# Two convolution blocks with normalisation, decaying scans and an MLP

A Trainium2 kernel in Tile, and a series of changes to it. Each change is traced through the code, then its result is given.

Phase A takes group statistics of `x`, projects it with `W_in` and stores eight rows at a time from `po` into the DRAM tiles `P_d`. Phase B walks blocks of four channels: `load_b` brings a `pin` and a `band` on the sync queue, `conv_b` convolves on the tensor engine, `scan_down` follows in the same step and `scan_up` in the next, `mix_b` fills `mos` one block later, and the sums in `mos` are stored to `M_d`. Phase C reads `M_d` back, normalises and projects with `W_out`, adds the input and stores `X1_d` through the `x1c` tiles; the last phases do the second convolution and the MLP. The phases run under `tc.manual_schedule()`, while Tile supplies the semaphores and makes a tile wait for the release of the slot or bytes that it reuses.

## The inputs

The reference program's inputs, by name, type and shape:

~~~text
x: float32 [8, 96, 96, 192]
L0_conv_W_in: float32 [192, 384]
L0_conv_b_in: float32 [384]
L0_conv_conv_w: float32 [384, 1, 3, 3]
L0_conv_ln_g: float32 [384]
L0_conv_ln_b: float32 [384]
L0_conv_W_out: float32 [384, 192]
L0_conv_b_out: float32 [192]
L1_conv_dw_kernel: float32 [7, 7, 1, 192]
L1_conv_dw_bias: float32 [192]
L1_conv_ln_gamma: float32 [192]
L1_conv_ln_beta: float32 [192]
L1_conv_w0: float32 [192, 768]
L1_conv_b0: float32 [768]
L1_conv_w1: float32 [768, 192]
L1_conv_b1: float32 [192]
L1_conv_gamma: float32 [192]
~~~

## The kernel

This version passes the check below. Parts that the changes do not touch are left out, as marked.

~~~python
from contextlib import ExitStack
import concourse.bass as bass
import concourse.tile as tile
from concourse import mybir
from concourse.masks import make_identity
from concourse._compat import with_exitstack
F32 = mybir.dt.float32
AF = mybir.ActivationFunctionType
ALU = mybir.AluOpType
AX = mybir.AxisListType
PSUM = bass.MemoryType.PSUM
DRAM = bass.MemoryType.DRAM
GROUPS = 32
GN_EPS = 1e-5
DECAY = 0.6
GAIN = 0.4
LN0_EPS = 1e-5
LN1_EPS = 1e-6
def rsqrt_eps(nc, pool, out, var, eps, neg_half, tag):
    rows, n = out.shape
    t = pool.tile([rows, n], F32, tag=tag, name=tag)
    nc.vector.tensor_scalar(t, var, eps, None, ALU.add)
    nc.gpsimd.tensor_tensor(out, t, neg_half[:rows, :n], ALU.pow)
def norm_steps(nc, pool, psum, tag, st, avg, count, neg_half, at_once):
# ... lines 25 to 27 left out
    rb = pool.tile([128, 2], F32, tag="gn_rb", name="gn_rb")
    t = {}
    def bank():
        return psum.tile([128, 512], F32, tag=tag, name="gn_ps")
    def means():
        ms = pool.tile([rows, 128], F32, tag="gn_ms", name="gn_ms")
# ... lines 34 to 39 left out
    def take_means():
        ps = t["ps"]
        t["gm"] = gm = pool.tile([rows, n], F32, tag="gn_gm", name="gn_gm")
        nc.vector.tensor_scalar(gm, ps[:rows, :n], 1.0 / sub, None, ALU.mult)
        t["mean"] = mean = pool.tile([128, 1], F32, tag="gn_mean", name="gn_mean")
        nc.vector.tensor_scalar(mean, ps[:, n : n + 1], -1.0 / sub, None, ALU.mult)
    def squares():
        gm = t["gm"]
        d = pool.tile([rows, n, sub], F32, tag="gn_d", name="gn_d", bufs=1)
# ... lines 49 to 55 left out
        ds = pool.tile([rows, 128], F32, tag="gn_ds", name="gn_ds")
# ... lines 57 to 61 left out
    def take_squares():
        ps = t["ps"]
        t["ve"] = ve = pool.tile([128, 1], F32, tag="gn_ve", name="gn_ve")
        nc.vector.tensor_scalar(ve, ps[:, 0:1], 1.0 / sub, GN_EPS, ALU.mult, ALU.add)
    def powers():
        nc.gpsimd.tensor_tensor(rb[:, 0:1], t["ve"], neg_half[:, 0:1], ALU.pow)
    def shift():
        nc.vector.tensor_tensor(rb[:, 1:2], t["mean"], rb[:, 0:1], ALU.mult)
# ... lines 70 to 74 left out
def conv_blocks_kernel(
    ctx: ExitStack,
    tc: tile.TileContext,
    x: bass.AP,
# ... lines 79 to 95 left out
):
    nc = tc.nc
    B, S, _, D = x.shape
    C = W_in.shape[1]
    EXP = w0.shape[1]
    assert x.shape[2] == S and D == 2 * S and C % 128 == 0 and EXP % 128 == 0
    NC = C // 128
    NE = EXP // 128
    GB = min(4, B)
    NG = B // GB
    L = 2 * S - 1
    GS = D // GROUPS
    by_tile = dict(reuse_waits="tile")
    const = ctx.enter_context(tc.tile_pool(name="const", bufs=1))
    dram = ctx.enter_context(tc.tile_pool(name="dram", bufs=1, space=DRAM))
    RB = 32
    NJ = S // RB
    P_d = [
        [dram.tile([128, RB + 2, GB, NJ, S], F32, name=f"P_{g}_{m}") for m in range(NC)]
        for g in range(NG)
    ]
    CC, WA = 4, 8
    PL_d = dram.tile([2 * CC, WA, NJ, S], F32, name="PL_d")
    CS = 2 * C // 3
    M_d = [dram.tile([S, n, B, S], F32, name=f"M_{n}") for n in (CS, C - CS)]
    PH = 3
    WV = S // PH
    NH = B // 2
    NV = 2
    WQ = WV // NV
    GC = 2 * GS
    NGC = D // GC
    ROWS = S * PH
    X1_d = [
        dram.tile([NH * ROWS + 1, NGC, NV, GC * WQ], F32, name=f"X1_{hf}") for hf in range(2)
    ]
    YG = 5
    Y_d = [
        [
            dram.tile(
                [ROWS, min(YG, GROUPS - g), NH, NV, GS * WQ], F32, name=f"Y_{hf}_{g}"
            )
            for g in range(0, GROUPS, YG)
# ... lines 139 to 141 left out
    ZL = 2 * RB + 2
    Z0_d = dram.tile([C, 3, ZL], F32, name="Z0_d")
    ZB_d = dram.tile([RB + 4, C, 3, RB], F32, name="ZB_d")
    HB = 21
    ZO = PH * (HB - 4)
    ZS = ZO + PH * 7
    ZW = 2 * ZS + 64
    Z1_d = dram.tile([D, PH, ZW + 64], F32, name="Z1_d")
    Z2_d = dram.tile([64, D, ZW], F32, name="Z2_d")
    ident = const.tile([128, 128], F32, name="ident")
    make_identity(nc, ident)
    neg_half = const.tile([128, 64], F32, name="neg_half")
# ... lines 154 to 159 left out
    SQ = 1.0 - DECAY * DECAY
    KAPPA = 1.0 / (0.25 * GAIN * SQ)
    ab_pool = ExitStack()
    mp = ab_pool.enter_context(tc.tile_pool(name="ab_const", bufs=1, **by_tile))
    mix = mp.tile([128, NJ, 128], F32, name="mix")
    zero = mp.tile([128, GB, S], F32, name="zero")
    nc.gpsimd.memset(zero, 0.0)
    nc.gpsimd.memset(mix, 0.0)
    dec = mp.tile([S, S], F32, name="dec")
    nc.vector.memset(dec, DECAY)
    nc.vector.memset(dec[:, 0:1], 0.0)
    up = mp.tile([S, S], F32, name="up")
    down = mp.tile([S, S], F32, name="down")
# ... lines 173 to 181 left out
    DH = D - 128
# ... lines 183 to 188 left out
    with ExitStack() as ph:
        cp = ph.enter_context(tc.tile_pool(name="a_const", bufs=1, **by_tile))
        xp = ph.enter_context(tc.tile_pool(name="a_x", bufs=6, **by_tile))
        sp = ph.enter_context(tc.tile_pool(name="a_small", bufs=2, **by_tile))
        tp = ph.enter_context(tc.tile_pool(name="a_t", bufs=2, **by_tile))
        op = ph.enter_context(tc.tile_pool(name="a_out", bufs=2, **by_tile))
        zp = ph.enter_context(tc.tile_pool(name="zprep", bufs=1, **by_tile))
        ps_t = ph.enter_context(tc.tile_pool(name="a_ps_t", bufs=2, space=PSUM, **by_tile))
        ps_m = ph.enter_context(tc.tile_pool(name="a_ps_m", bufs=2 * NC, space=PSUM, **by_tile))
        avg = zp.tile([S, 128], F32, name="avg")
        nc.vector.memset(avg, 1.0 / S)
        win = cp.tile([128, 3, C], F32, name="win")
        for p, k, c in spans:
            nc.scalar.dma_start(win[p, k], W_in[c])
        bin_ = zp.tile([128, NC], F32, name="bin_")
        with nc.allow_non_contiguous_dma(reason="one bias per partition"):
            nc.scalar.dma_start(bin_, b_in.rearrange("(m p) -> p m", p=128))
        member = cp.tile([128, 2, GROUPS, GS], F32, name="member")
# ... lines 207 to 212 left out
        k0 = zp.tile([128, NC, 3, 3], F32, name="k0")
        k1 = zp.tile([49, D], F32, name="k1")
        z0 = zp.tile([128, NC, 3, ZL], F32, name="z0")
        z1 = zp.tile([S, 2, PH, ZW + 64], F32, name="z1")
        k1t = zp.tile([S, 2, 7, 7], F32, name="k1t")
        pad = zp.tile([S, D * WV // S], F32, name="pad")
# ... lines 219 to 226 left out
        def spread_kernels():
# ... lines 228 to 232 left out
            kps = ps_t.tile([128, 512], F32, tag="pt", name="kps")
# ... lines 234 to 260 left out
        NK = RB // WA
        xq = {}
        def load_a(n, j):
            b, k = divmod(n, NK)
            if j == 0:
                xq[n] = xp.tile([S, NJ, WA, D], F32, tag="xq", name=f"xq_{n}")
            w = j * RB + k * WA
            nc.sync.dma_start(xq[n][:, j], x[b, :, w : w + WA, :])
        def stats_a(b):
            st = sp.tile([S, GROUPS, NK, 6], F32, tag="gn_st", name="gn_st")
            def step(k, g):
                nc.vector.bn_stats(
                    st[:, g, k],
                    xq[b * NK + k].rearrange("p j w c -> p (j w) c")[:, :, g * GS : (g + 1) * GS],
                )
            last, rb = norm_steps(nc, sp, ps_t, "pt", st, avg, NJ * WA * GS // 2, neg_half, True)
            cols = sp.tile([128, 3, 2], F32, tag="cols", name="cols")
            held = []
            def spread():
                ps = ps_t.tile([128, 512], F32, tag="pt", name="ps_col")
# ... lines 281 to 289 left out
            def keep():
                nc.vector.tensor_copy(cols.rearrange("p k a -> p (k a)"), held[0][:, 0:6])
            bn = [lambda k=k, g=g: step(k, g) for k in range(NK) for g in range(GROUPS)]
            return bn, last + [spread, keep], cols
        def turn(u, cols, xT, k):
            xw = xq[u // NJ][:, u % NJ].rearrange("p (j i) c -> p j (i c)", i=2)
            pt = ps_t.tile([128, WA // 2, S], F32, tag="pt", name="pt")
# ... lines 297 to 305 left out
        def project_full(xT):
            pms = {}
            for m in range(NC):
                for q in range(2):
                    pms[m, q] = ps_m.tile([128, WA // 2, S], F32, tag="pm", name="pm")
# ... lines 311 to 317 left out
            return pms
        def project_rest(xT, pms, po, j):
            for m in range(NC):
                for q in range(2):
# ... lines 322 to 329 left out
            for m in range(NC):
                for q in range(2):
# ... lines 332 to 334 left out
                    else:
                        nc.scalar.activation(
                            dst, pms[m, q], AF.Identity, bias=bias, scale=1.0
                        )
        def store_a(po, b, k):
            at, g = b % GB, b // GB
            final = b == B - 1 and k == NK - 1
            def whole(m, eng):
                eng.dma_start(
                    P_d[g][m][:, k * WA : (k + 1) * WA, at].rearrange("p r j h -> p r (j h)"),
                    po[:, m].rearrange("p r j h -> p r (j h)"),
                )
# ... lines 347 to 363 left out
        def zero_edge(i):
            g, m, e = i // (2 * NC), i // 2 % NC, i % 2
            nc.gpsimd.dma_start(
                P_d[g][m][:, RB + e, :, e * (NJ - 1)], zero
            )
        def fill_mix(i):
            for k, (ck, jk) in enumerate(place[i]):
                for n, (cn, jn) in enumerate(place[i]):
                    if ck == cn < CC - 1:
                        nc.vector.tensor_copy(
                            mix[k * RB : (k + 1) * RB, i, n * RB : (n + 1) * RB],
# ... lines 375 to 384 left out
        def rows_0(kh):
            src = bass.AP(
                tensor=Z0_d.tensor,
                offset=Z0_d.offset + kh * ZL + 1,
                ap=[[3 * ZL, C], [1, RB], [1, RB]],
            )
            nc.sync.dma_start(ZB_d[:RB, :, kh].rearrange("r c o -> c r o"), src)
        def rows_edge(i):
            src = bass.AP(
                tensor=Z0_d.tensor,
                offset=Z0_d.offset + (i % 2) * (RB + 1),
                ap=[[3 * ZL, C], [ZL, 3], [1, RB]],
            )
            nc.sync.dma_start(ZB_d[RB + i], src)
        n_t = S // WA
        n_x = B * NK
        rest = {3: spread_kernels, 4: store_kernels}
        rest |= {5 + i: lambda i=i: zero_edge(i) for i in range(2 * NG * NC)}
        rest |= {17 + i: lambda i=i: fill_mix(i) for i in range(NJ)}
        rest |= {21 + 12 * p: lambda p=p: rows_1(p) for p in range(PH)}
        rest |= {57 + 12 * p: lambda p=p: rows_0(p) for p in range(3)}
        rest |= {84 + i: lambda i=i: rows_edge(i) for i in range(4)}
        share = (11, 11, 10, 16, 16, 16, 16, 16, 16, 0, 0, 0)
        ends = {(9, 0): 1, (10, 0): 1, (10, 1): 2, (11, 0): 2}
        assert n_t == len(share) and sum(share) == NK * GROUPS
        with tc.manual_schedule():
            for n in range(NK):
                for j in range(NJ):
                    load_a(n, j)
            for n in range(NK, 6):
                for j in range(NJ):
                    load_a(n, j)
            load_kernels()
# ... lines 418 to 420 left out
            xT = tp.tile([128, 3, WA // 2, S], F32, tag="xT", name="xT")
            for k in range(3):
                turn(0, cols, xT, k)
            for b in range(B):
                more = b + 1 < B
                for t in range(n_t):
                    u = b * n_t + t
                    n, j = divmod(u - 2, NJ)
                    if j == 0 and n + 6 < n_x:
                        for j in range(NJ):
                            load_a(n + 6, j)
                    if t == 0 and more:
                        bn, last, nxt_cols = stats_a(b + 1)
                    if u in rest:
                        rest[u]()
                    def ahead(n):
                        if more:
                            for _ in range(n):
                                bn.pop(0)()
                    def end(i):
                        if more:
                            for _ in range(ends.get((t, i), 0)):
                                last.pop(0)()
                    cur = xT
                    if t + 1 < n_t or more:
                        to = cols if t + 1 < n_t else nxt_cols
                        xT = tp.tile([128, 3, WA // 2, S], F32, tag="xT", name="xT")
                        turn_next = lambda k: turn(u + 1, to, xT, k)
                    else:
                        turn_next = lambda k: None
                    k, j = divmod(t, NJ)
                    if j == 0:
                        po = op.tile([128, NC, WA, NJ, S], F32, tag="po", name="po")
# ... lines 454 to 457 left out
                    turn_next(2)
                    project_rest(cur, pms, po, j)
                    end(1)
                    ahead(share[t] - share[t] // 2)
                    turn_next(1)
                    if j == NJ - 1:
                        late_a = store_a(po, b, k)
                if more:
                    cols = nxt_cols
    NI = len(place)
    gn_pool = ExitStack()
    gp = gn_pool.enter_context(tc.tile_pool(name="gn", bufs=1, side="right", **by_tile))
    pre = gp.tile([128, 2 * GS, ZW], F32, tag="band", name="c_pre")
# ... lines 471 to 476 left out
    def load_pre():
        nc.gpsimd.memset(mean_w, 1.0 / C)
        nc.sync.dma_start(wo, W_out.rearrange("(m p) d -> p m d", p=128))
        with nc.allow_non_contiguous_dma(reason="one value per partition"):
            nc.sync.dma_start(gb[:, 0], ln_g.rearrange("(m p) -> p m", p=128))
            nc.sync.dma_start(gb[:, 1], ln_b.rearrange("(m p) -> p m", p=128))
        nc.sync.dma_start(bo, b_out.partition_broadcast(128))
    def spread_pre():
        for m in range(NC):
            nc.gpsimd.tensor_copy(lnb[:, m], gb[:, 1, m : m + 1].to_broadcast([128, 128]))
    with ExitStack() as ph:
        bp_ = ph.enter_context(tc.tile_pool(name="b_in", bufs=4, **by_tile))
        wp = ph.enter_context(tc.tile_pool(name="b_work", bufs=6, **by_tile))
        op = ph.enter_context(tc.tile_pool(name="b_out", bufs=3, **by_tile))
        ps_c = ph.enter_context(tc.tile_pool(name="b_ps_c", bufs=1, space=PSUM, **by_tile))
        ps_l = ph.enter_context(tc.tile_pool(name="b_ps_l", bufs=4, space=PSUM, **by_tile))
        ps_a = ph.enter_context(tc.tile_pool(name="b_ps_a", bufs=2, space=PSUM, **by_tile))
        decay = ps_c.tile([128, B, S], F32, name="decay")
        nc.vector.memset(decay, DECAY)
        nc.vector.memset(decay[:, :, 0:1], 0.0)
        decay_f = decay.rearrange("p b h -> p (b h)")
        tiles_b, bands_b = {}, {}
        def tile_b(k):
            tiles_b[k] = bp_.tile(
                [128, CC, GB, NJ, S], F32, tag=f"pin{k // 2 % 2}", name=f"pin_{k}", bufs=2
            )
        def tile_band_b(k):
            return bp_.tile([128, CC, 3, RB], F32, tag="band", name=f"band0_{k}")
        def load_band_b(k):
            c = slice(k * CC, (k + 1) * CC)
            if k not in bands_b:
                bands_b[k] = tile_band_b(k)
            for g in range(NG):
                p = g * 64
                nc.sync.dma_start(
                    bands_b[k][p : p + RB + 4].rearrange("p c t o -> p (c t o)"),
                    ZB_d[:, c].rearrange("r c t o -> r (c t o)"),
                )
        def load_pin_b(k, g, last=False):
            if k not in tiles_b:
                tile_b(k)
            m, c = divmod(k * CC, 128)
            c = slice(c, c + CC)
            pin, p = tiles_b[k], g * 64
            def part(lo, hi, b=slice(0, GB), j=slice(0, NJ)):
                nc.sync.dma_start(
                    pin[p + lo : p + hi, :, b, j].rearrange("p c b j h -> p c (b j h)"),
                    P_d[g][m][c, lo:hi, b, j].rearrange("c r b j h -> r c (b j h)"),
                )
            if last:
                part(0, RB - WA)
                part(RB - WA, RB, slice(0, GB - 1))
                part(RB, RB + 1, slice(0, GB - 1))
                part(RB, RB + 1, slice(GB - 1, GB), slice(0, 1))
            else:
                part(0, RB)
                part(RB, RB + 1)
            part(RB + 1, RB + 2)
        def last_pin_b(k, eng):
            pin, p = tiles_b[k], (NG - 1) * 64
            c = slice(k * CC, (k + 1) * CC)
            eng.dma_start(
                pin[p + RB - WA : p + RB, :, GB - 1].rearrange("p c j h -> p c (j h)"),
                PL_d[c].rearrange("c r j h -> r c (j h)"),
            )
            eng.dma_start(
                pin[p + RB : p + RB + 1, :, GB - 1, 1:].rearrange("p c j h -> p c (j h)"),
                PL_d[c, WA - 1 :, : NJ - 1].rearrange("c o j h -> o c (j h)"),
            )
        def load_b(k):
            for g in range(NG):
                load_pin_b(k, g)
            load_band_b(k)
            return bands_b[k], tiles_b[k]
        def conv_b(band, pin, i, last):
            pls = [ps_l.tile([128, GB, S], F32, tag="pl", name="pl") for _ in range(NG)]
            for n, kh in enumerate((1, 0, 2)):
                lo, hi = max(0, 1 - kh), S - max(0, kh - 1)
                for at, (c, j) in enumerate(place[i]):
                    for g in range(NG):
                        rows = slice(g * 64, g * 64 + RB + 2)
                        nc.tensor.matmul(
                            pls[g][at * RB : (at + 1) * RB, :, lo:hi],
                            band[rows, c, kh, :],
                            pin[rows, c, :, NJ - 1 - j, lo + kh - 1 : hi + kh - 1],
                            start=(n == 0),
                            stop=(n == 2),
                        )
            loc = wp.tile([128, NG, GB * S], F32, tag="loc", name="loc")
            for g in range(NG):
                nc.scalar.copy(loc[:, g], pls[g].rearrange("p b h -> p (b h)"))
            at = slice(i * RB, (i + 1) * RB)
            for g in range(NG):
                nc.scalar.copy(last[at, g], pls[g][at].rearrange("p b h -> p (b h)"))
            return loc
        def mix_b(loc, last, mo, i):
            for q in range(NG):
                pa = ps_a.tile([128, GB * S], F32, tag="pa", name="pa")
                for n, (c, j) in enumerate(place[i]):
                    at = slice(n * RB, (n + 1) * RB)
                    if c < CC - 1:
                        nc.tensor.matmul(pa[at], mix[:, i, at], loc[:, q], start=True, stop=True)
                    else:
# ... lines 580 to 585 left out
        def scan_down(loc):
            z = wp.tile([128, NG, GB * S], F32, tag="z", name="z")
            zf = z.rearrange("p q n -> p (q n)")
            nc.vector.tensor_tensor_scan(
                zf, decay_f, loc.rearrange("p q n -> p (q n)"), 0.0, ALU.mult, ALU.add
            )
            ends = zf.rearrange("p (b h) -> p b h", h=S)[:, :, S - 1]
            nc.gpsimd.tensor_scalar(ends, ends, 1.0 / SQ, None, ALU.mult)
            return z
        def scan_up(z):
            zr = z.rearrange("p q n -> p (q n)")[:, ::-1]
            nc.vector.tensor_tensor_scan(zr, decay_f, zr, 0.0, ALU.mult, ALU.add)
        def store_steps(mo, o, i, engs=(nc.gpsimd,)):
            m, lo = divmod(o * 2 * CC, CS)
            runs, steps = [], []
            for at, (c, j) in enumerate(place[i]):
                if runs and runs[-1][1] == c:
                    runs[-1][3] += 1
                else:
                    runs.append([at, c, j, 1])
            for at, c, j, n in runs:
                eng = engs[len(steps) % len(engs)]
                steps.append(
                    lambda eng=eng, at=at, c=c, j=j, n=n: eng.dma_start(
                        M_d[m][
                            j * RB : (j + n) * RB, lo + c : lo + 2 * CC : CC
                        ].rearrange("w c b h -> w c (b h)"),
                        mo[at * RB : (at + n) * RB, :, i].rearrange("p k q n -> p k (q n)"),
                    )
                )
            return steps
        n_k = C // CC
        with tc.manual_schedule():
            tile_b(2)
            bands_b[0] = tile_band_b(0)
            for g in range(NG):
                for k in range(2):
                    load_pin_b(k, g, g == NG - 1)
            for k in range(2):
                load_band_b(k)
            nc.sync.dma_start(
                PL_d.rearrange("c r j h -> c (r j h)"),
                po[: 2 * CC, 0].rearrange("c r j h -> c (r j h)"),
            )
            last_pin_b(0, nc.sync)
            last_pin_b(1, nc.scalar)
            for step in late_a[:2]:
                step()
            loads = [(bands_b[k], tiles_b[k]) for k in range(2)] + [load_b(2)]
            for step in late_a[2:]:
                step()
            locs, lasts, zs, mos, todo = {}, {}, {}, {}, []
            def add(k, i):
                m = mos[k // 2][:, k % 2, i].rearrange("p q (j n) -> p q j n", j=3)
                z = zs.pop((k, i)).rearrange("p q (n j) -> p q j n", j=3)
                eng = nc.vector if k == n_k - 1 else nc.gpsimd
                eng.tensor_tensor(m, m, z, ALU.add)
            up_next = None
            late_b = []
            for n in range(NI * (n_k + 1)):
                k, i = divmod(n, NI)
                z = None
                if (k, i) == (n_k - 6, 0):
                    load_pre()
                if (k, i) == (n_k - 4, 0):
                    spread_pre()
                if k < n_k:
                    if i == 0:
                        band, pin = loads.pop(0)
                        if k + 3 < n_k:
                            loads.append(load_b(k + 3))
                        lasts[k] = wp.tile(
                            [S, NG, GB * S], F32, tag="last", name="last", bufs=3
                        )
                    locs[k, i] = conv_b(band, pin, i, lasts[k])
                    z = zs[k, i] = scan_down(locs[k, i])
                if up_next is not None:
                    scan_up(up_next)
                up_next = z
                for _ in range(2):
                    if todo:
                        todo.pop(0)()
                if k:
                    k -= 1
                    if i == 0 and k % 2 == 0:
                        mos[k // 2] = op.tile(
# ... lines 672 to 674 left out
                    add(k, i)
                    if k == n_k - 1:
                        assert not todo
                        late_b += store_steps(mos[k // 2], k // 2, i, (nc.scalar,))
                    elif k % 2 and i == NI - 1:
                        for i in range(NI):
                            engs = (nc.sync if k == n_k - 3 else nc.gpsimd,)
                            todo += store_steps(mos[k // 2], k // 2, i, engs)
    ab_pool.close()
    cp = ctx.enter_context(tc.tile_pool(name="e_const", bufs=1, **by_tile))
    w0w = cp.tile([128, 2, EXP], F32, name="w0w")
    w1g = cp.tile([128, NE, D], F32, name="w1g")
    b0g = cp.tile([128, NE], F32, name="b0g")
    b1g = cp.tile([128, D], F32, name="b1g")
    NI = D // GC
    dwb = cp.tile([128, NI, GS], F32, name="dwb")
    aff = cp.tile([128, 2, 2], F32, name="aff")
    def load_weights():
        steps = []
        own = 5 * GS
        for part in range(8):
            k, q = divmod(part, 4)
# ... lines 697 to 737 left out
    NT = 3
    HG = HB - 6
    NB = 2 * NT
    KB = HB * PH
    assert (NB - 1) * HG + HB == S
    early = ctx.enter_context(tc.tile_pool(name="d_early", bufs=1, **by_tile))
    s1 = early.tile([128, 2, NH, 2, GROUPS], F32, name="s1")
# ... lines 745 to 748 left out
    def load_raw(n, t, eng=None):
# ... lines 750 to 758 left out
        raw = pool.tile([128, NH, NV, GC, WQ], F32, tag="raw", name="raw", bufs=bufs)
# ... lines 760 to 773 left out
    def load_band(n, eng=None):
        i = todo[n][1]
        pool = early if n >= N1 else (early, gp, d_pools[1])[n % 3]
        bands[n] = band = pool.tile([128, GC, ZW], F32, tag="band", name="band1")
# ... lines 778 to 782 left out
    def make_xin(n):
        pool = d_pools[0 if n >= N1 else n % 2]
        xins[n] = pool.tile([128, NT, NH, GC, WV], F32, tag="xin", name="xin")
# ... lines 786 to 799 left out
        def spread():
            g, band = i % 2, bands[n]
            nc.vector.tensor_copy(
                band[(1 - g) * 64 : (2 - g) * 64], band[g * 64 : (g + 1) * 64]
            )
# ... lines 805 to 810 left out
    blk = gp.tile([128, 128], F32, name="blk")
    pick = gp.tile([128, NH, 128], F32, name="pick")
    lsc = gp.tile([128, D], F32, name="lsc")
    sts = {}
    def norm_c(hf, bank):
# ... lines 816 to 818 left out
        rb = gp.tile([128, 2, GROUPS], F32, tag="gn_rb", name="gn_rb")
        t = {}
        def means():
            t["in"] = ms = gp.tile([128, GROUPS], F32, tag="gn_ms", name="gn_ms")
            nc.vector.tensor_reduce(ms, sv[:, :, :, 1], AX.X, ALU.add)
        def total():
            t["ps"] = bank()
            nc.tensor.matmul(t["ps"][:, :GROUPS], blk, t["in"], start=True, stop=True)
        def squares():
            total()
            t["gm"] = gm = gp.tile([128, GROUPS], F32, tag="gn_gm", name="gn_gm")
            nc.vector.tensor_scalar(gm, t["ps"][:, :GROUPS], 1.0 / sub, None, ALU.mult)
            d = gp.tile([128, GROUPS, sub], F32, tag="gn_d", name="gn_d")
# ... lines 832 to 841 left out
            t["in"] = ds = gp.tile([128, GROUPS], F32, tag="gn_ds", name="gn_ds")
            nc.vector.tensor_reduce(ds, d, AX.X, ALU.add)
        def powers():
            total()
            ve = gp.tile([128, GROUPS], F32, tag="gn_ve", name="gn_ve")
            nc.vector.tensor_scalar(
                ve, t["ps"][:, :GROUPS], 1.0 / sub, GN_EPS, ALU.mult, ALU.add
            )
            nc.gpsimd.tensor_tensor(rb[:, 0], ve, neg_half[:, :GROUPS], ALU.pow)
        def shift():
            nc.vector.scalar_tensor_tensor(
                rb[:, 1], t["gm"], -1.0, rb[:, 0], ALU.mult, ALU.mult
            )
# ... lines 855 to 869 left out
        return [means, squares, powers, shift, spread]
    with ExitStack() as ph:
        cp = ph.enter_context(tc.tile_pool(name="c_const", bufs=1, **by_tile))
        xp = ph.enter_context(tc.tile_pool(name="c_x", bufs=2, **by_tile))
        ip = ph.enter_context(tc.tile_pool(name="c_in", bufs=4, **by_tile))
        sp = ph.enter_context(tc.tile_pool(name="c_small", bufs=2, **by_tile))
        ps_s = ph.enter_context(tc.tile_pool(name="c_ps_s", bufs=1, space=PSUM, **by_tile))
        ps_t = ph.enter_context(tc.tile_pool(name="c_ps_t", bufs=3, space=PSUM, **by_tile))
        ps_o = ph.enter_context(tc.tile_pool(name="c_ps_o", bufs=4, space=PSUM, **by_tile))
        NJ3 = 3
        QH = S // NJ3
        wc = cp.tile([128, NC, D + 1], F32, name="wc")
        cst = cp.tile([128, D], F32, name="cst")
        def make_wc(stores):
            ps = ps_s.tile([128, 512], F32, tag="gn_ps", name="ps_w")
            nc.gpsimd.memset(wc[:, :, D:], 1.0 / C)
            for m in range(NC):
                nc.scalar.activation(
                    wc[:, m, :D], wo[:, m], AF.Identity, scale=gb[:, 0, m : m + 1]
                )
            for step in stores:
                step()
            for lo, lhs, rhs in ((D, lnb, wo), (0, None, wc)):
                for m in range(NC):
                    nc.tensor.matmul(
                        ps[:, lo : lo + D],
                        mean_w if lhs is None else lhs[:, m],
                        rhs[:, m, :D],
                        start=(m == 0),
                        stop=(m == NC - 1),
                    )
            for m in range(NC):
                nc.vector.tensor_tensor(wc[:, m, :D], wc[:, m, :D], ps[:, :D], ALU.subtract)
            nc.vector.tensor_tensor(cst, bo, ps[:, D : 2 * D], ALU.add)
            nc.gpsimd.memset(blk, 0.0)
            for b in range(NH):
                q = slice(b * QH, (b + 1) * QH)
                nc.gpsimd.memset(blk[q, q], 1.0 / QH)
                nc.gpsimd.tensor_copy(
                    pick[:, b], ident[:, b * QH : b * QH + 1].to_broadcast([128, 128])
                )
        M_f = [m.rearrange("w c b h -> w c (b h)") for m in M_d]
        x_f = x.rearrange("b h w c -> (b h) w c")
        def place_c(u):
            hf, n = divmod(u, ROWS // NJ3)
            return (hf, *divmod(n, WV))
        mts, xrs = {}, {}
        def load_m(u, k):
            hf, p, v = place_c(u)
            w = v * PH + p
            if u not in mts:
                mts[u] = ip.tile([128, NC, NH * S], F32, tag="mt", name="mt")
            m = (slice(0, CS // 128), slice(CS // 128, NC))[k]
            nc.sync.dma_start(
                mts[u][:, m],
                M_f[k][S - 1 - w, :, hf * NH * S : (hf + 1) * NH * S].rearrange(
                    "(m c) n -> c m n", c=128
                ),
            )
        def load_x(u):
            hf, p, v = place_c(u)
            w = v * PH + p
            xrs[u] = ip.tile([128, NJ3, D], F32, tag="xr", name="xr", bufs=5)
            nc.sync.dma_start(
                xrs[u],
                x_f[hf * NH * S : (hf + 1) * NH * S, w].rearrange("(i j) c -> i j c", j=NJ3),
            )
        def load_c(u):
            for k in range(2):
                load_m(u, k)
            load_x(u)
        def turn_c(mt, pt, j, ms):
            for m in ms:
                nc.tensor.transpose(
                    pt[:, m * 128 : (m + 1) * 128], mt[:, m, j * 128 : (j + 1) * 128], ident
                )
        def project_c(mt, po, j, ms):
            for m in ms:
                nc.tensor.matmul(
                    po,
                    mt[:, m, j * 128 : (j + 1) * 128],
                    wc[:, m],
# ... lines 952 to 954 left out
        def tile_pt():
            return ps_t.tile([128, C], F32, tag="pt", name="pt")
        def tile_po():
            pa = ps_o.tile([128, 2, D + 1], F32, tag="po", name="po")
            pb = ps_o.tile([128, 2, D + 1], F32, tag="po", name="po")
            return [pa[:, 0], pa[:, 1], pb[:, 0]]
        def square_c(pt, po, var, j):
            mean = sp.tile([128, 1], F32, tag="mean", name="mean", bufs=4)
            nc.scalar.copy(mean, po[:, D:])
            sq = sp.tile([128, C], F32, tag="sq", name="sq", bufs=1)
            nc.scalar.activation(
                sq, pt, AF.Square, bias=mean, scale=-1.0, accum_out=var[:, j : j + 1]
            )
        def scale_c(var):
            ve = sp.tile([128, NJ3], F32, tag="ve", name="ve")
            nc.vector.tensor_scalar(ve, var, 1.0 / C, LN0_EPS * KAPPA**2, ALU.mult, ALU.add)
            rs = sp.tile([128, NJ3], F32, tag="rs", name="rs")
            nc.gpsimd.tensor_tensor(rs, ve, neg_half[:, :NJ3], ALU.pow)
            return rs
        def finish_c(x1c, v, pos, rs, xr):
            for j in range(NJ3):
                nc.vector.scalar_tensor_tensor(
                    x1c[:, j, :, v],
                    pos[j][:, :D],
                    rs[:, j : j + 1],
                    xr[:, j],
                    ALU.mult,
                    ALU.add,
                )
        def group_steps(x1c, n):
            hf, n = divmod(n, n_s)
            if n == 0:
                sts[hf] = gp.tile([128, GROUPS, n_s, 6], F32, tag="gn_st", name="gn_st")
            st = sts[hf]
            def step(g):
                nc.vector.bn_stats(
                    st[:, g, n],
                    x1c[:, :, g * GS : (g + 1) * GS].rearrange("p j c v -> p j (c v)"),
                )
            bn = [lambda g=g: step(g) for g in range(GROUPS)]
            steps = [bn[j : j + 3] for j in range(0, len(bn), 3)]
            if (hf, n) == (0, n_s - 1):
                bank = lambda: ps_s.tile([128, 512], F32, tag="gn_ps", name="gn_ps")
                steps += [[f] for f in norm_c(0, bank)]
            return steps
        NX = 4
        def store_c(x1c, n, j, q):
            hf, n = divmod(n, n_s)
            p, a = divmod(n, NV)
            r = j * PH + p
            k = slice(q * NGC // NX, (q + 1) * NGC // NX)
            nc.sync.dma_start(
                X1_d[hf][r : r + 127 * NJ3 * PH + 1 : NJ3 * PH, k, a],
                x1c[:, j].rearrange("i (g c) v -> i g (c v)", c=GC)[:, k],
            )
        n_u = 2 * PH * WV
        held = x1c = None
        steps, stores, first_d = [], [], []
        with tc.manual_schedule():
            for u in range(3):
                load_m(u, 0)
            make_wc(late_b)
            for u in range(3):
                load_m(u, 1)
                load_x(u)
            pos_c = {u: tile_po() for u in range(2)}
            pts_c = {j: tile_pt() for j in range(NJ3)}
            for j in range(NJ3):
                turn_c(mts[0], pts_c[j], j, range(NC - 1))
            for u in range(2):
                for j in range(0, NJ3, 2):
                    project_c(mts[u], pos_c[u][j], j, range(NC - 1))
            weights = load_weights()
            for u in range(n_u + 1):
                if weights and u >= 8:
                    with nc.allow_non_contiguous_dma(reason="one value per partition"):
                        nc.scalar.dma_start(*weights.pop(0))
# ... lines 1032 to 1035 left out
                if u == n_u - 36:
                    early_d = [lambda: load_band(0)]
                    early_d += [lambda t=t: load_raw(0, t) for t in range(NT)]
                    early_d += [lambda: load_band(1)]
                if u >= n_u - 36 and u % 3 == 0 and early_d:
                    early_d.pop(0)()
                if u == n_u - 14:
# ... lines 1043 to 1045 left out
                if u >= n_u - 14:
                    for step in first_d[:3]:
                        step()
                    del first_d[:3]
                if held is not None:
                    rs = scale_c(held[1])
                if u < n_u:
                    mt, xr = mts.pop(u), xrs.pop(u)
                    nc.gpsimd.tensor_tensor(
                        xr, xr, cst.unsqueeze(1).to_broadcast([128, NJ3, D]), ALU.add
                    )
                    var = sp.tile([128, NJ3], F32, tag="var", name="var")
                    ms = [range(NC - 1 if u in pos_c and j != 1 else 0, NC) for j in range(NJ3)]
                    pos = pos_c.pop(u) if u in pos_c else tile_po()
                    for j in range(NJ3):
                        pt = pts_c.pop(j) if j in pts_c else tile_pt()
                        turn_c(mt, pt, j, range(0 if u else NC - 1, NC))
# ... lines 1063 to 1067 left out
                if held is not None:
                    n, v = divmod(u - 1, WQ)
                    if v == 0:
                        x1c = xp.tile([128, NJ3, D, WQ], F32, tag="x1c", name="x1c")
                    finish_c(x1c, v, held[0], rs, held[2])
                    if v == WQ - 1:
                        steps += group_steps(x1c, n)
                        stores += [
                            lambda x=x1c, n=n, j=j, q=q: store_c(x, n, j, q)
                            for j in range(NJ3)
                            for q in range(NX)
                        ]
# ... lines 1080 to 1086 left out
    WE = 8
    NJ3 = 3
    per = WQ // WE
    n_y = 2 * PH * NV * NJ3
    n_u = n_y * per
    NP = WE // 2
    CK = 32
    HV = WE // 2
    ya, yb, rs_, yTs, gs, hps = {}, {}, {}, {}, {}, {}
    out_f = out.rearrange("b h w c -> (b h) w c")
    ip = ctx.enter_context(tc.tile_pool(name="e_in", bufs=2, **by_tile))
    sp = ctx.enter_context(tc.tile_pool(name="e_small", bufs=3, **by_tile))
    ps_h = ctx.enter_context(tc.tile_pool(name="e_ps_h", bufs=6, space=PSUM, **by_tile))
    ps_y = ctx.enter_context(tc.tile_pool(name="d_ps", bufs=2, space=PSUM, **by_tile))
    ring = [0]
    def bank(pool=None):
        if pool is None:
            pool = ps_h if ring[0] % 8 < 6 else ps_y
            ring[0] += 1
        return pool.tile([128, 512], F32, tag="hp", name="hp")
    def make_yo(n):
        po = d_pools[0 if n >= N1 else n % 2]
        yos[n] = po.tile([128, NB, NH * NV, GS, WQ], F32, tag="yo", name="yo")
    def conv_d(n, c, pool=None):
        hf, i = todo[n]
        xin, band = xins[n], bands[n]
        if n not in yos:
            make_yo(n)
        pys = [
# ... lines 1116 to 1153 left out
    def place(n):
        n, j = divmod(n, NJ3)
        n, a = divmod(n, NV)
        return (*divmod(n, PH), a, j)
    def load_y(n):
# ... lines 1159 to 1163 left out
        def begin():
            ya[n] = ip.tile([128, NH, CK, WQ], F32, tag="ya", name=f"ya_{n}")
            yb[n] = ip.tile([128, NH * CK * WQ + HV], F32, tag="yb", name=f"yb_{n}")
            nc.gpsimd.memset(yb[n][2 * CK :, NH * CK * WQ :], 0.0)
# ... lines 1168 to 1191 left out
    def load_r(n, eng=nc.sync):
        hf, p, a, j = place(n)
        rs_[n] = rp.tile([128, D, WQ], F32, tag="r", name=f"r_{n}")
        r = j * PH + p
        eng.dma_start(
            rs_[n].rearrange("i (g c) v -> i g (c v)", c=GC),
            X1_d[hf][r : r + 127 * NJ3 * PH + 1 : NJ3 * PH, :, a],
        )
    def bias_r(n):
        nc.gpsimd.tensor_tensor(
            rs_[n], rs_[n], b1g.unsqueeze(2).to_broadcast([128, D, WQ]), ALU.add
        )
    def view_b(n):
        return yb[n][:, HV:].rearrange("p (b c v) -> p b c v", b=NH, c=CK)
    def norm_steps_e(u):
        n, t = divmod(u, per)
        t_ = {}
        def both(w):
            return (
                ya[n][:, :, :, t * WE : (t + 1) * WE],
                view_b(n)[:, :, :, t * WE : t * WE + w],
            )
        def total():
            T = sp.tile([CK, 4, NH, WE + HV], F32, tag="T", name="T", bufs=2)
            for q in range(4):
                nc.vector.tensor_copy(T[:, q], t_["s"][q * CK : (q + 1) * CK])
            t_["tot"] = tot = sp.tile([CK, NH, WE], F32, tag="tot", name="tot", bufs=2)
# ... lines 1219 to 1226 left out
        def spread(of):
            t_["m"] = m = sp.tile([128, 2, NH, WE], F32, tag="m", name="m", bufs=2)
# ... lines 1229 to 1238 left out
        def apply(op):
            for k, y in enumerate(both(WE)):
                nc.vector.tensor_tensor(
                    y, y, t_["m"][:, k].unsqueeze(2).to_broadcast(list(y.shape)), op
                )
        def sums():
            t_["s"] = s = sp.tile([128, NH, WE + HV], F32, tag="s", name="s", bufs=2)
            for y, w in zip(both(HV), (slice(0, WE), slice(WE, WE + HV))):
                nc.vector.tensor_reduce(
                    s[:, :, w], y.rearrange("p b c v -> p b v c"), AX.X, ALU.add
                )
        def mean():
            tot = total()
            nc.vector.tensor_scalar(tot, tot, 1.0 / D, None, ALU.mult)
            spread(tot)
        def center():
            apply(ALU.subtract)
        def square():
            t_["sq"] = sq = sp.tile([128, NH, WE + HV, CK], F32, tag="sq", name="sq", bufs=1)
            for y, w in zip(both(HV), (slice(0, WE), slice(WE, WE + HV))):
                nc.scalar.activation(
                    sq[:, :, w].rearrange("p b v c -> p b c v"), y, AF.Square
                )
        def squares():
            t_["s"] = s = sp.tile([128, NH, WE + HV], F32, tag="s", name="s", bufs=2)
            nc.vector.tensor_reduce(s, t_["sq"], AX.X, ALU.add)
        def powers():
            var = total()
            nc.vector.tensor_scalar(var, var, 1.0 / D, LN1_EPS, ALU.mult, ALU.add)
            t_["rs"] = rs = sp.tile([CK, NH, WE], F32, tag="rs", name="rs", bufs=2)
# ... lines 1269 to 1274 left out
        def scale():
            spread(t_["rs"])
            apply(ALU.mult)
        return [sums, mean, center, square, squares, powers, scale]
    def turn_in(u, k):
# ... lines 1280 to 1282 left out
        if k == 0:
            yTs[u] = yp.tile([128, 3, HV, NH, CK], F32, tag="yT", name="yT")
# ... lines 1285 to 1290 left out
    def first_layer(u, part, parts, pool):
        if u == n_u:
            return
        if part == 0:
            gs[u] = tp.tile([128, NE, 2, NP * 128], F32, tag="g", name="g")
# ... lines 1296 to 1322 left out
    def second_layer(u, k, pool):
# ... lines 1324 to 1339 left out
        xo = tp.tile([128, 2, D], F32, tag="xo", name="xo", bufs=3)
# ... lines 1341 to 1352 left out
    with tc.manual_schedule():
        with tc.tile_pool(name="d_own", bufs=1, side="right", **by_tile) as own:
# ... lines 1355 to 1410 left out
        yp = ctx.enter_context(tc.tile_pool(name="e_yT", bufs=2, side="right", **by_tile))
        d_pools[2] = yp
        load_raw(N1, NT - 1)
        rp = ctx.enter_context(tc.tile_pool(name="e_r", bufs=2, side="right", **by_tile))
        tp = ctx.enter_context(tc.tile_pool(name="e_t", bufs=2, side="right", **by_tile))
# ... lines 1416 to 1430 left out
        def slot():
            if slots and u >= 2:
                for step in slots.pop(0):
                    step()
            for step in loads[:14]:
                step()
            del loads[:14]
# ... lines 1438 to 1485 left out
_INS = [
# ... lines 1487 to 1504 left out
def kernel(**inputs):
# ... lines 1506 to 1512 left out
    for name in _INS:
        a = _np.ascontiguousarray(inputs[name])
        arrays[f"in_{name}_dram"] = a
        args.append(
            nc.dram_tensor(
# ... lines 1518 to 1521 left out
    args.append(nc.dram_tensor("out_0_dram", shape, F32, kind="ExternalOutput").ap())
# ... lines 1523 to 1527 left out
~~~

## The check

Each version is built for the chip and then run in the instruction-level simulator with its race detector on. The run must end, and the outputs must be finite and agree with the reference within bounds. A version can fail by a data race (a PSUM bank conflict among them), a semaphore race, a deadlock, NaN or inf, wrong values, a read of memory that it has not written, or a refusal by the build. The simulator fills memory that was never written with NaN and refuses most reads of bytes that still belong to an earlier tile. Tile gives a tile its slot at its first write; tiles of one tag take their slots in the order in which the code first writes them, while other ready work may be reordered; a deadlock over slots is found when the kernel is built.

## Change 1, to the kernel above

This one passes the check and is taken as given; some later changes start from it.

~~~diff
--- before.py
+++ after.py
@@ -115,7 +115,7 @@
         for g in range(NG)
     ]
     CC, WA = 4, 8
-    PL_d = dram.tile([2 * CC, WA, NJ, S], F32, name="PL_d")
+    PL_d = dram.tile([WA, 2 * CC, NJ, S], F32, name="PL_d")
     CS = 2 * C // 3
     M_d = [dram.tile([S, n, B, S], F32, name=f"M_{n}") for n in (CS, C - CS)]
     PH = 3
@@ -407,6 +407,7 @@
         share = (11, 11, 10, 16, 16, 16, 16, 16, 16, 0, 0, 0)
         ends = {(9, 0): 1, (10, 0): 1, (10, 1): 2, (11, 0): 2}
         assert n_t == len(share) and sum(share) == NK * GROUPS
+        ctx.enter_context(tc.manual_schedule())
         with tc.manual_schedule():
             for n in range(NK):
                 for j in range(NJ):
@@ -537,11 +538,11 @@
             c = slice(k * CC, (k + 1) * CC)
             eng.dma_start(
                 pin[p + RB - WA : p + RB, :, GB - 1].rearrange("p c j h -> p c (j h)"),
-                PL_d[c].rearrange("c r j h -> r c (j h)"),
+                PL_d[:, c].rearrange("r c j h -> r c (j h)"),
             )
             eng.dma_start(
                 pin[p + RB : p + RB + 1, :, GB - 1, 1:].rearrange("p c j h -> p c (j h)"),
-                PL_d[c, WA - 1 :, : NJ - 1].rearrange("c o j h -> o c (j h)"),
+                PL_d[WA - 1 :, c, : NJ - 1].rearrange("o c j h -> o c (j h)"),
             )
         def load_b(k):
             for g in range(NG):
@@ -624,16 +625,12 @@
             for k in range(2):
                 load_band_b(k)
             nc.sync.dma_start(
-                PL_d.rearrange("c r j h -> c (r j h)"),
-                po[: 2 * CC, 0].rearrange("c r j h -> c (r j h)"),
+                PL_d.rearrange("r c j h -> c r (j h)"),
+                po[: 2 * CC, 0].rearrange("c r j h -> c r (j h)"),
             )
             last_pin_b(0, nc.sync)
             last_pin_b(1, nc.scalar)
-            for step in late_a[:2]:
-                step()
-            loads = [(bands_b[k], tiles_b[k]) for k in range(2)] + [load_b(2)]
-            for step in late_a[2:]:
-                step()
+            loads = [(bands_b[k], tiles_b[k]) for k in range(2)]
             locs, lasts, zs, mos, todo = {}, {}, {}, {}, []
             def add(k, i):
                 m = mos[k // 2][:, k % 2, i].rearrange("p q (j n) -> p q j n", j=3)
@@ -652,13 +649,24 @@
                 if k < n_k:
                     if i == 0:
                         band, pin = loads.pop(0)
-                        if k + 3 < n_k:
+                        if k == 0:
+                            load_pin_b(2, 0)
+                        elif k + 3 < n_k:
                             loads.append(load_b(k + 3))
                         lasts[k] = wp.tile(
                             [S, NG, GB * S], F32, tag="last", name="last", bufs=3
                         )
                     locs[k, i] = conv_b(band, pin, i, lasts[k])
                     z = zs[k, i] = scan_down(locs[k, i])
+                if n == 1:
+                    for step in late_a[:2]:
+                        step()
+                    load_pin_b(2, 1)
+                    load_band_b(2)
+                    loads += [(bands_b[2], tiles_b[2]), load_b(3)]
+                elif n == 2:
+                    for step in late_a[2:]:
+                        step()
                 if up_next is not None:
                     scan_up(up_next)
                 up_next = z
@@ -870,7 +878,9 @@
         return [means, squares, powers, shift, spread]
     with ExitStack() as ph:
         cp = ph.enter_context(tc.tile_pool(name="c_const", bufs=1, **by_tile))
-        xp = ph.enter_context(tc.tile_pool(name="c_x", bufs=2, **by_tile))
+        xps = [
+            ph.enter_context(tc.tile_pool(name=f"c_x{n}", bufs=1, **by_tile)) for n in range(2)
+        ]
         ip = ph.enter_context(tc.tile_pool(name="c_in", bufs=4, **by_tile))
         sp = ph.enter_context(tc.tile_pool(name="c_small", bufs=2, **by_tile))
         ps_s = ph.enter_context(tc.tile_pool(name="c_ps_s", bufs=1, space=PSUM, **by_tile))
@@ -914,10 +924,15 @@
             hf, n = divmod(u, ROWS // NJ3)
             return (hf, *divmod(n, WV))
         mts, xrs = {}, {}
+        first = early.tile([128, NB, NH * NV, GS, WQ], F32, tag="yo", name="mt0")
+        first = first.rearrange("p l n c v -> p (l n c v)")
+        first = first.rearrange("p (u n) -> p u n", n=NC * NH * S)
         def load_m(u, k):
             hf, p, v = place_c(u)
             w = v * PH + p
-            if u not in mts:
+            if u not in mts and u < 3:
+                mts[u] = first[:, u].rearrange("p (m n) -> p m n", m=NC)
+            elif u not in mts:
                 mts[u] = ip.tile([128, NC, NH * S], F32, tag="mt", name="mt")
             m = (slice(0, CS // 128), slice(CS // 128, NC))[k]
             nc.sync.dma_start(
@@ -1016,6 +1031,7 @@
             make_wc(late_b)
             for u in range(3):
                 load_m(u, 1)
+            for u in range(3):
                 load_x(u)
             pos_c = {u: tile_po() for u in range(2)}
             pts_c = {j: tile_pt() for j in range(NJ3)}
@@ -1068,7 +1084,7 @@
                 if held is not None:
                     n, v = divmod(u - 1, WQ)
                     if v == 0:
-                        x1c = xp.tile([128, NJ3, D, WQ], F32, tag="x1c", name="x1c")
+                        x1c = xps[1 - n % 2].tile([128, NJ3, D, WQ], F32, tag="x1c", name="x1c")
                     finish_c(x1c, v, held[0], rs, held[2])
                     if v == WQ - 1:
                         steps += group_steps(x1c, n)
~~~

## Change 2, on top of change 1

~~~diff
--- before.py
+++ after.py
@@ -924,15 +924,10 @@
             hf, n = divmod(u, ROWS // NJ3)
             return (hf, *divmod(n, WV))
         mts, xrs = {}, {}
-        first = early.tile([128, NB, NH * NV, GS, WQ], F32, tag="yo", name="mt0")
-        first = first.rearrange("p l n c v -> p (l n c v)")
-        first = first.rearrange("p (u n) -> p u n", n=NC * NH * S)
         def load_m(u, k):
             hf, p, v = place_c(u)
             w = v * PH + p
-            if u not in mts and u < 3:
-                mts[u] = first[:, u].rearrange("p (m n) -> p m n", m=NC)
-            elif u not in mts:
+            if u not in mts:
                 mts[u] = ip.tile([128, NC, NH * S], F32, tag="mt", name="mt")
             m = (slice(0, CS // 128), slice(CS // 128, NC))[k]
             nc.sync.dma_start(
@@ -1031,7 +1026,6 @@
             make_wc(late_b)
             for u in range(3):
                 load_m(u, 1)
-            for u in range(3):
                 load_x(u)
             pos_c = {u: tile_po() for u in range(2)}
             pts_c = {j: tile_pt() for j in range(NJ3)}
~~~

The change removes the `first` tile from `early`, gives every `mts[u]` a tile of the `mt` tag in `ip`, and issues `load_x(u)` directly after `load_m(u, 1)`. Two things are to be checked: whether the four `mt` slots suffice for the tiles loaded before the loop frees one, and whether no load on the sync queue waits for bytes whose release depends on a later instruction of that queue.

`ip` has `bufs=4`, and the code ahead of the loop writes three `mt` tiles, for `u` 0 to 2. Their readers are `turn_c` and `project_c` on the tensor queue. All that unit 0 needs, `load_m(0, 0)`, `load_m(0, 1)` and `load_x(0)`, is on the sync queue before the loop starts. A later load that wants unit 0's slot therefore waits for reads whose inputs are already issued. Three of four slots are taken at the loop's start, and the fourth is spare.

`load_m(u, 0)` reads `M_d[0]`, channels 0 to 255. The last block pair starts at channel 47 × 8 = 376, so `late_b` writes `M_d[1]` only, on `nc.scalar`, inside `make_wc` and before any `load_m(u, 1)`. Those stores read `mos[47]`, finished by `nc.gpsimd` and `nc.vector`; the scalar instructions in front of them need `wo` and `gb`, which `load_pre` loaded earlier on the sync queue. `load_x` reads the input `x` and fills three of five `xr` slots. Whatever older bytes these loads wait for, the release needs no later sync instruction.

Verdict: it passes the check.

Result: the version passed the check.

## Change 3, on top of change 1

~~~diff
--- before.py
+++ after.py
@@ -930,9 +930,7 @@
         def load_m(u, k):
             hf, p, v = place_c(u)
             w = v * PH + p
-            if u not in mts and u < 3:
-                mts[u] = first[:, u].rearrange("p (m n) -> p m n", m=NC)
-            elif u not in mts:
+            if u not in mts:
                 mts[u] = ip.tile([128, NC, NH * S], F32, tag="mt", name="mt")
             m = (slice(0, CS // 128), slice(CS // 128, NC))[k]
             nc.sync.dma_start(
~~~

The change makes `load_m` take every `mts[u]` from the `mt` tag of `ip`, while the `first` tile and its views in `early` stay declared. Two things are to be checked: whether a `yo` tile that is declared but never accessed leaves later `yo` tiles of `early` able to get their slot, and whether the four `mt` slots cover the loads issued before the loop releases one.

After the diff no instruction touches `first`: the `tile()` call and two `rearrange` calls only name views, and `load_m` fills `mts[u]` from `ip`. Tile hands out a slot at the first write. A tile that is never written takes no `yo` slot of `early` and has no reader to wait for. Its shape, `[128, NB, NH * NV, GS, WQ]`, is the one in `make_yo`, so it does not enlarge such a slot. `make_yo` is defined after this loop, and its first tile from `early` finds the slot empty.

The `mt` tag has `bufs=4`. The calls `load_m(u, 0)` for `u` 0 to 2 take three slots, and `load_m(u, 1)` writes the other channels of the same tiles. The three `load_x` calls take three of five `xr` slots. All loads of units 0 to 2 are on the sync queue before the loop. A later `mt` load that reuses unit 0's slot waits for `turn_c` and `project_c` of lap 0, and those need only loads that stand ahead of it. The slots cover the start and are released in turn.

Verdict: it passes the check.

Result: the version passed the check.

## Change 4, on top of change 2

~~~diff
--- before.py
+++ after.py
@@ -649,9 +649,7 @@
                 if k < n_k:
                     if i == 0:
                         band, pin = loads.pop(0)
-                        if k == 0:
-                            load_pin_b(2, 0)
-                        elif k + 3 < n_k:
+                        if k + 3 < n_k:
                             loads.append(load_b(k + 3))
                         lasts[k] = wp.tile(
                             [S, NG, GB * S], F32, tag="last", name="last", bufs=3
~~~

The change drops the `k == 0` branch with `load_pin_b(2, 0)`, so the first block step also appends `load_b(k + 3)` to `loads`. Two things are to be checked: whether both `g` halves of `tiles_b[2]` are written before `conv_b` reads them, and whether `loads` yields the blocks in the order in which the loop consumes them.

In the version it starts from, `load_pin_b(2, 0)` is the only write of `tiles_b[2]` on partitions 0 to 33. With it gone, the call at `n == 1` fills the `g = 1` half alone, so `conv_b` would read an unwritten half. The order of `loads` breaks too: 0 is popped, `load_b(3)` is appended, and `n == 1` adds 2 and 3, giving 1, 3, 2, 3. Block 2 would get block 3's tiles, and `tiles_b[2]` is first read at `k = 3`.

An earlier step fails before either. `load_b(3)` now runs at `n == 0`. Its `load_pin_b(3, 1)` has `last=False`, so `part(0, RB)` reads `P_d[1][0]`, channels 12 to 15, rows 0 to 31, all four batches. Rows 24 to 31 of batch 3 belong to the last `po` (`b = 7`, `k = 3`), whose stores are kept in `late_a`; this is why blocks 0 and 1 fetch them from `PL_d`. `late_a[:2]` first runs at `n == 1`. A store that comes later in the code gives the load nothing to wait for, so 4 × 8 × 3 × 96 elements are read unwritten, as NaN.

Verdict: it produces NaN or inf.

Result: the version produced NaN or inf.

~~~text
NonfiniteError: P_1_0_63 has 9216 nan elements, 6.25%
~~~

## Change 5, to the kernel above

~~~diff
--- before.py
+++ after.py
@@ -870,7 +870,9 @@
         return [means, squares, powers, shift, spread]
     with ExitStack() as ph:
         cp = ph.enter_context(tc.tile_pool(name="c_const", bufs=1, **by_tile))
-        xp = ph.enter_context(tc.tile_pool(name="c_x", bufs=2, **by_tile))
+        xps = [
+            ph.enter_context(tc.tile_pool(name=f"c_x{n}", bufs=1, **by_tile)) for n in range(2)
+        ]
         ip = ph.enter_context(tc.tile_pool(name="c_in", bufs=4, **by_tile))
         sp = ph.enter_context(tc.tile_pool(name="c_small", bufs=2, **by_tile))
         ps_s = ph.enter_context(tc.tile_pool(name="c_ps_s", bufs=1, space=PSUM, **by_tile))
@@ -1068,7 +1070,7 @@
                 if held is not None:
                     n, v = divmod(u - 1, WQ)
                     if v == 0:
-                        x1c = xp.tile([128, NJ3, D, WQ], F32, tag="x1c", name="x1c")
+                        x1c = xps[1 - n % 2].tile([128, NJ3, D, WQ], F32, tag="x1c", name="x1c")
                     finish_c(x1c, v, held[0], rs, held[2])
                     if v == WQ - 1:
                         steps += group_steps(x1c, n)
~~~

The change replaces the two-slot pool `c_x` with two one-slot pools, and takes each `x1c` from `xps[1 - n % 2]`. Two things are to be checked: whether the `bn_stats` and `store_c` reads of the `x1c` two groups back are issued before `finish_c` writes that pool's next tile, and whether the pool first written, `c_x1`, lies on bytes whose earlier tiles can be released by then.

The loop makes a new `x1c` when `v == 0`, for `n` from 0 to 11. Groups 0, 2, 4 and so on use `xps[1]`, groups 1, 3, 5 and so on use `xps[0]`, each with one slot. Tile `n` therefore follows tile `n - 2` in its slot. With two slots under one tag the requirement was this same one: tile `n - 1` fills one slot, and the other is freed by the `bn_stats` and `store_c` reads of tile `n - 2`. Those reads are appended to `steps` and `stores` at the same `v == WQ - 1` and issued by lines that the diff does not touch, so they stand where they stood relative to the next `finish_c`.

Each `x1c` has 3 × 192 × 16 floats, 36,864 bytes per partition, so the two pools take the 73,728 bytes of the old one. The first write, to `c_x1`, is `finish_c` at `u = 1` on the vector engine. Older tiles on those bytes belong to closed pools of the first two phases. The last accesses to such tiles in the code are the `late_b` stores, issued by `make_wc(late_b)` before the loop, and these depend on nothing in the loop. The wait ends and no circle forms.

Verdict: it passes the check.

Result: the version passed the check.
